# A change to a kernel

A Trainium2 kernel in Tile. Each change is traced through the code before it is run; then its result is given, and at the end why.

## The inputs

From the reference program:

~~~python
kernel_name = 'mk_hybrid_d1_jaxref_r4_4eb8dd'
~~~

The reference program's inputs, by name, type and shape:

~~~text
L0_attn_a_x: float32 [4, 1024, 256]
L0_attn_a_Wq: float32 [256, 256]
L0_attn_a_Wk: float32 [256, 256]
L0_attn_a_Wv: float32 [256, 256]
L0_attn_a_Wo: float32 [256, 256]
L0_attn_b_w_qkv: float32 [768, 256]
L0_attn_b_w_fc: float32 [256, 256]
L0_attn_b_b_fc: float32 [256]
L0_attn_b_gamma: float32 [256]
L0_attn_b_beta: float32 [256]
L0_ffn_norm_scale: float32 [256]
L0_ffn_gate_w: float32 [256, 8]
L0_ffn_gate_b: float32 [8]
L0_ffn_mlp1_w: float32 [8, 256, 1024]
L0_ffn_mlp1_b: float32 [8, 1024]
L0_ffn_mlp2_w: float32 [8, 512, 256]
L0_ffn_mlp2_b: float32 [8, 256]
~~~

## The kernel

This version passes the check below. Parts that the changes do not touch are left out, as marked.

~~~python
from contextlib import ExitStack
import concourse.bass as bass
import concourse.tile as tile
from concourse import mybir
from concourse.masks import make_identity
from concourse._compat import with_exitstack
F32 = mybir.dt.float32
F32R = mybir.dt.float32r
BF16 = mybir.dt.bfloat16
I32 = mybir.dt.int32
AF = mybir.ActivationFunctionType
ALU = mybir.AluOpType
AX = mybir.AxisListType
ET = mybir.EngineType
PSUM = bass.MemoryType.PSUM
DRAM = bass.MemoryType.DRAM
P = 128
EPS = 1e-5
MASKED = -(2.0**100)
D = 256
KC = 2
E = 8
I = 512
NI = I // P
RB = 2
BLK = RB * P
META = 5
ROW = D + META
BATCH_REGS = 4
class Lanes:
    def __init__(self):
        self.lanes = {}
    def add(self, lane, gen, parts, slots):
        self.lanes.setdefault(lane, []).append([gen, parts / slots, 0.0])
    def slot(self):
        for tasks in list(self.lanes.values()):
            if tasks:
                tasks[0][2] += tasks[0][1]
                while tasks and tasks[0][2] > 0.0:
                    parts = next(tasks[0][0], "end")
                    if parts == "end":
                        tasks.pop(0)
                    else:
                        tasks[0][2] -= parts or 1
    def finish(self, lane):
# ... lines 46 to 53 stand in the diff
    def tile(self, *a, **k):
        self.n += 1
        return self.pools[self.n % len(self.pools)].tile(*a, **k)
class Net:
    ROUTE_PARTS = 60
    EARLY, EARLY_TILES = 12, 6
    def __init__(self, ctx, tc, T, args):
        self.tc, self.nc, self.args = tc, tc.nc, args
        self.T = T
        self.NTT = T // 512
        self.CAP = T
        self.NBLK = 2 * T // BLK + E - 1
        self.USUAL = 2 * T // BLK + E // 2
        nc = tc.nc
        self.const = const = ctx.enter_context(tc.tile_pool(name="const", bufs=1))
        self.dram = ctx.enter_context(tc.tile_pool(name="dram", bufs=1, space=DRAM))
        ident = self.ident = const.tile([P, P], F32, tag="ident", name="ident")
        make_identity(nc, ident)
        self.neghalf = const.tile([P, 8], F32, tag="neghalf", name="neghalf")
        nc.gpsimd.memset(self.neghalf, -0.5)
    def moe_setup(self, early):
        nc, const, dram, T = self.nc, self.const, self.dram, self.T
        a = self.args
        self.ones_h = const.tile([P, P], BF16, tag="ones_h", name="ones_h")
        nc.gpsimd.memset(self.ones_h, 1.0)
        self.before_h = const.tile([P, P], BF16, tag="before_h", name="before_h")
        nc.gpsimd.memset(self.before_h, 1.0)
        nc.gpsimd.affine_select(
            out=self.before_h, in_=self.before_h, compare_op=ALU.is_gt, fill=0.0, base=0,
            pattern=[[1, P]], channel_multiplier=-1,
        )
        self.rank = const.tile([P, E], F32, tag="rank", name="rank")
        nc.gpsimd.iota(
            self.rank, pattern=[[-1, E]], base=E, channel_multiplier=0,
            allow_small_or_imprecise_dtypes=True,
        )
        self.region = const.tile([P, E], F32, tag="region", name="region")
        nc.gpsimd.iota(
            self.region, pattern=[[self.CAP + BLK, E]], base=0, channel_multiplier=0,
            allow_small_or_imprecise_dtypes=True,
# ... lines 94 to 168 left out
    def route(self, r, tt, xt, pool, ps, ps_tag, alone=False, later=None):
# ... lines 170 to 225 left out
        if alone:
            pg = ps.tile([P, NS, E], F32, tag=ps_tag, name=f"pg_{nm}")
            for i in range(NS):
                normalised(i, (nc.vector, nc.scalar)[i % 2])
            for i in range(NS):
                pt = ps.tile([P, KC, P], F32, tag=ps_tag, name=f"ptu_{nm}_{i}")
# ... lines 232 to 236 left out
        else:
# ... lines 238 to 242 left out
            for kc in range(KC):
                pt = ps.tile([P, NS, P], F32, tag=ps_tag, name=f"ptu_{nm}_{kc}")
# ... lines 245 to 250 left out
            pg = ps.tile([P, NS, E], F32, tag=ps_tag, name=f"pg_{nm}")
# ... lines 252 to 293 left out
        pr = ps.tile([P, NS + 1, E], F32, tag=ps_tag, name=f"pr_{nm}")
# ... lines 295 to 315 left out
        def send():
            for k in range(2):
                for i in range(NS):
# ... lines 319 to 324 left out
                    if tt >= self.EARLY_TILES:
                        self.tc.add_to_no_dep_group(f"late{r}", s.ins)
                    yield
        if tt == self.EARLY_TILES - 1:
            yield from self.early_table(r, pool, ps, ps_tag)
        if later:
            later(send())
        else:
            yield from send()
    def table_entries(self, r, ps, ps_tag, lo, rank, row):
# ... lines 335 to 337 left out
        pe = ps.tile([P, P], F32, tag=ps_tag, name=f"pe_tab_{r}{lo}")
        nc.tensor.matmul(pe, rank.to_broadcast([P, P]), self.ident, start=True, stop=True)
        nc.vector.tensor_copy(tabe[:, lo:hi], pe[:, : hi - lo])
        pt = ps.tile([1, P], F32, tag=ps_tag, name=f"pt_tab_{r}{lo}")
# ... lines 342 to 346 left out
    def places(self, small, nb, order, skip):
        nc = self.nc
        cum, end, done, tab = small("cum", [E, E]), small("end", [E]), small("done", [E]), small("tab", [2])
        nc.vector.tensor_tensor(cum, order, nb.unsqueeze(1).to_broadcast([P, E, E]), ALU.mult)
        nc.vector.tensor_reduce(out=end, in_=cum, axis=AX.X, op=ALU.add)
        nc.vector.tensor_scalar(done, end, self.blk, None, ALU.is_le)
        nc.vector.tensor_reduce(out=tab[:, 0:1], in_=done, axis=AX.X, op=ALU.add)
        nc.vector.tensor_tensor(done, skip, done, ALU.mult)
        nc.vector.tensor_reduce(out=tab[:, 1:2], in_=done, axis=AX.X, op=ALU.add)
        nc.vector.scalar_tensor_tensor(tab[:, 1:2], self.blk, float(BLK), tab[:, 1:2], ALU.mult, ALU.add)
        return end, tab
    def early_table(self, r, pool, ps, ps_tag):
# ... lines 359 to 371 left out
        end, tab = self.places(small, nb, self.downto, skip)
# ... lines 373 to 377 left out
        self.table_entries(r, ps, ps_tag, 0, rank, tab[:, 1:2])
# ... lines 379 to 383 left out
        nc.vector.tensor_tensor(first, end, nb, ALU.subtract)
        nc.vector.tensor_scalar(first, first, float(self.EARLY), None, ALU.min)
        self.gone = gone = small("gone", [E])
        nc.vector.tensor_scalar(gone, end, float(self.EARLY), None, ALU.min)
# ... lines 388 to 390 left out
    def table(self, r, pool, ps, ps_tag):
# ... lines 392 to 400 left out
        )[1]
        for e in range(E):
            s = nc.sync.dma_start(out=self.slots[r][bass.ds(regs[e], BLK), :], in_=self.pads)
            self.tc.declare_no_dep(s.ins, group=f"sl{r}", reason="rows that no token has")
            for group in ("sl", "late"):
                self.tc.add_to_no_dep_group(f"{group}{r}", s.ins)
        gone = self.gone
        cnt, nb, nbi = small("cnt", [E]), small("nb", [E]), small("nbi", [E], I32)
        nc.vector.tensor_tensor(cnt, self.base, self.region, ALU.subtract)
        nc.vector.scalar_tensor_tensor(cnt, cnt, float(BLK - 1), gone, ALU.add, ALU.subtract)
        nc.vector.tensor_copy(nbi, cnt)
        nc.vector.tensor_scalar(nbi, nbi, BLK.bit_length() - 1, None, ALU.logical_shift_right)
        nc.vector.tensor_copy(nb, nbi)
        skip = small("skip", [E])
        nc.vector.tensor_scalar(skip, nb, -float(BLK), float(self.CAP + BLK), ALU.mult, ALU.add)
        nc.vector.tensor_tensor(skip, skip, gone, ALU.subtract)
        nc.vector.tensor_tensor(skip[:, : E - 1], skip[:, : E - 1], gone[:, 1:], ALU.add)
        end, tab = self.places(small, nb, self.upto, skip)
        nc.vector.tensor_scalar(
            tab[:, 1:2], tab[:, 1:2], gone[:, 0:1], float(E * (self.CAP + BLK)), ALU.add, ALU.min
        )
        rank = small("rank", [1])
        nc.vector.tensor_scalar(tab[:, 0:1], tab[:, 0:1], float(E - 1), None, ALU.min)
        nc.vector.tensor_scalar(rank, tab[:, 0:1], -1.0, float(E), ALU.mult, ALU.add)
        self.table_entries(r, ps, ps_tag, self.EARLY, rank, tab[:, 1:2])
        nc.vector.tensor_scalar(
            tabi[:, 0, self.NBLK : self.NBLK + 1], end[0:1, E - 1 : E], float(self.EARLY), None, ALU.add
        )
    def expert_weights(self, ctx):
        n = len(self.w1)
        pool = ctx.enter_context(self.tc.tile_pool(name=f"w{n}", bufs=1, side="right"))
        self.w1.append(pool.tile([P, 2, KC, 2 * I], F32R, tag="w1", name=f"w1_{n}"))
        self.w2.append(pool.tile([P, 2, NI, D], F32R, tag="w2", name=f"w2_{n}"))
    def first_weights(self):
        for n in range(len(self.w1)):
            for layer in range(2):
                self.load_weights(n, layer, slice(E - 1, E))
    def load_weights(self, n, layer, e):
        into, src = ((self.w1, self.w1s), (self.w2, self.w2s))[layer]
        self.nc.sync.dma_start(
# ... lines 441 to 447 stand in the diff
        p4 = ctx.enter_context(tc.tile_pool(name=f"e{r}_4", bufs=4))
        ps_h = ctx.enter_context(tc.tile_pool(name=f"e{r}_ph", bufs=3, space=PSUM))
        ps_t = ctx.enter_context(tc.tile_pool(name=f"e{r}_pt", bufs=2, space=PSUM))
        ps_y = ctx.enter_context(tc.tile_pool(name=f"e{r}_py", bufs=1, space=PSUM))
        NH = NI // 2
        st = [dict() for _ in range(self.NBLK)]
        regs = {}
        def load_regs(i, name, row, engines, hi):
            if i % BATCH_REGS == 0:
                n = min(BATCH_REGS, self.NBLK - i)
                regs[name] = nc.values_load_multi_w_load_instructions(
                    tabi[0:1, row, i : i + n], engines=engines, min_val=0, max_val=hi,
                    skip_runtime_bounds_check_because="the table is made with this bound",
                )[1]
            return regs[name][i % BATCH_REGS]
        def load(i):
            s = st[i]
            row = load_regs(i, "row", 1, [ET.SP], E * (self.CAP + BLK))
            s["x"] = p4.tile([P, RB, ROW], F32, tag="x", bufs=8, name=f"x_{r}_{i}")
            d = nc.sync.dma_start(
                out=s["x"], in_=self.slots[r][bass.ds(row, BLK), :].rearrange("(p j) c -> p j c", j=RB)
            )
            if i < self.EARLY:
                tc.declare_no_dep(d.ins, group=f"late{r}", reason="rows of the tiles before")
        def load_w(i, layer):
            e = load_regs(i, f"e_sp{layer}", 0, [ET.SP], E - 1)
            new = load_regs(i, f"new{layer}", 2, [ET.SP], E - 1)
            with tc.If(new > 0):
                self.load_weights(i % 2, layer, bass.ds(e, 1))
            if layer:
                b2 = st[i]["b2"] = p4.tile([P, D], F32, tag="b2", name=f"b2_{r}_{i}")
                nc.sync.dma_start(
                    out=b2, in_=self.args["b2"][bass.ds(e, 1)].rearrange("a d -> (a d)").partition_broadcast(P)
                )
        def transpose_x(i):
            s = st[i]
            pt = s["pt"] = ps_t.tile([P, KC, BLK], F32, tag="xT", name=f"pxT_{r}_{i}")
            for kc in range(KC):
                for j in range(RB):
                    nc.tensor.transpose(
# ... lines 488 to 507 left out
        def layer1(i, hf, g):
            s = st[i]
            w1 = self.w1[i % 2]
            ph = s["ph", hf, g] = ps_h.tile([P, NH, BLK], F32, tag="h", name=f"ph_{r}_{i}_{hf}{g}")
            for n in range(NH):
                c = g * I + (hf * NH + n) * P
# ... lines 514 to 519 left out
        def bias(i, hf, g):
            s = st[i]
            if g == 0:
                s["gl", hf] = p2.tile([P, 2, NH, BLK], F32, tag="gl", name=f"gl_{r}_{i}_{hf}")
            gl, ph = s["gl", hf], s["ph", hf, g]
            for n in range(NH):
                b1 = s["b1"][:, g, hf * NH + n : hf * NH + n + 1]
# ... lines 527 to 530 left out
        def gate(i, hf):
            s = st[i]
            gl = s["gl", hf]
            sig = s["sig", hf] = p2.tile([P, NH, BLK], F32, tag="sig", name=f"sig_{r}_{i}_{hf}")
# ... lines 535 to 540 left out
        def split_h(i, hf):
            s = st[i]
            gl = s["gl", hf]
            hT = s["hT", hf] = p2.tile([P, 2, NH, BLK], F32R, tag=f"hT{hf}", name=f"hT_{r}_{i}_{hf}")
            nc.scalar.copy(hT[:, 0], gl[:, 1])
            nc.vector.tensor_tensor(hT[:, 1], gl[:, 1], hT[:, 0].bitcast(F32), ALU.subtract)
        def layer2(i):
            s = st[i]
            py = s["py"] = ps_y.tile([P, RB, D], F32, tag="y", name=f"py_{r}_{i}")
            for j in range(RB):
                for hf in range(2):
                    todo = [(hx, hw, n) for hx, hw in ((0, 0), (0, 1), (1, 0)) for n in range(NH)]
                    for m, (hx, hw, n) in enumerate(todo):
                        nc.tensor.matmul(
                            py[:, j], s["hT", hf][:, hx, n, j * P : (j + 1) * P],
                            self.w2[i % 2][:, hw, hf * NH + n, :],
                            start=(hf == 0 and m == 0), stop=(hf == 1 and m == len(todo) - 1),
                        )
        def weigh(i):
            s = st[i]
            y = s["y"] = p4.tile([P, RB, D], F32, tag="y", bufs=3, name=f"y_{r}_{i}")
            nc.vector.tensor_tensor(y, s["py"], s["b2"].unsqueeze(1).to_broadcast([P, RB, D]), ALU.add)
        def scale(i):
            s = st[i]
            for j in range(RB):
                nc.scalar.mul(s["y"][:, j], s["y"][:, j], s["w"][:, j, 0:1])
        def store(i):
            s = st[i]
            for j in range(RB):
                d = nc.gpsimd.indirect_dma_start(
                    out=self.acc[r],
                    out_offset=bass.IndirectOffsetOnAxis(ap=s["x"][:, j, D : D + 1].bitcast(I32), axis=0),
                    in_=s["y"][:, j], in_offset=None, compute_op=ALU.add, bounds_check=self.T - 1, oob_is_err=False,
                )
                tc.declare_no_dep(d.ins, group=f"y{r}_{i}", reason="different rows of one block")
                tc.add_to_no_dep_group(f"y{r}_{i}", d.ins)
                if i < self.EARLY:
                    tc.declare_no_dep(d.ins, group=f"late_acc{r}", reason="tokens of the tiles before")
            st[i] = None
        AHEAD = 6
        def go(lo, hi):
            for i in range(lo, min(lo + AHEAD, hi)):
                load(i)
                if i == lo + 2:
                    for j in range(lo, lo + 2):
                        load_w(j, 0)
                        load_w(j, 1)
            for s in range(lo - 2, hi + 2):
                if lo + AHEAD <= s + AHEAD < hi:
                    load(s + AHEAD)
                up, now, prev = lo <= s + 2 < hi, lo <= s + 1 < hi, lo <= s < hi
                if up:
                    transpose_x(s + 2)
                if lo <= s - 1 < hi:
                    weigh(s - 1)
                if up:
# ... lines 597 to 602 stand in the diff
                    scale(s - 1)
                    store(s - 1)
                if prev:
# ... lines 606 to 616 stand in the diff
                    layer1(s + 1, 1, 1)
                    bias(s + 1, 1, 1)
                    split_h(s + 1, 0)
                    if s + 3 < hi:
# ... lines 621 to 626 stand in the diff
        with tc.manual_schedule(engines={ET.PE, ET.DVE, ET.Activation}):
            go(0, USUAL)
            n_all = nc.values_load_multi_w_load_instructions(
                tabi[0:1, 0, self.NBLK : self.NBLK + 1], engines=list(mybir.ALL_ENGINES), min_val=0,
                max_val=self.NBLK, skip_runtime_bounds_check_because="no more blocks can be needed",
            )[1][0]
            with tc.If(n_all > USUAL):
                go(USUAL, self.NBLK)
    def attention_a(self, ctx, first, done, background, freed, last):
        nc, tc, a = self.nc, self.tc, self.args
        B, S, H, DK = 4, 1024, 16, 16
        HPG, NG, TB, NS = 4, 4, 512, 4
        NH, NT = S // TB, S // P
        main = ExitStack()
        def pool(name, bufs, ctx=main, **k):
            return ctx.enter_context(tc.tile_pool(name=name, bufs=bufs, **k))
        kept = pool("a_k", 2, ctx)
        ps_k = pool("a_ps_k", 2, ctx, space=PSUM)
        wp = pool("a_w", 1)
        p2 = pool("a_2", 2)
        pe = pool("a_es", 14)
        ps_s = pool("a_ps_s", 3, space=PSUM)
        ps_x = Banks(ps_k, pool("a_ps_x", 2, space=PSUM))
        ps_v = pool("a_ps_v", 1, space=PSUM)
        xs, res = {}, {}
        def load_x(into, tag, b, h):
            into[b, h] = (first if into is xs else kept).tile([P, NS, D], F32, tag=tag, bufs=2, name=f"{tag}_{b}_{h}")
            nc.sync.dma_start(
                out=into[b, h], in_=a["x"][b, h * TB : (h + 1) * TB, :].rearrange("(n p) d -> p n d", p=P)
            )
        w, raw = {}, {}
        def load_w(name):
            w[name] = (kept if name == "wo" else first).tile([P, 2, KC, D], F32R, tag=name, bufs=1, name=f"{name}_sb")
            raw[name] = pe.tile([P, KC, D], F32, tag="es", name=f"{name}_raw")
            nc.scalar.dma_start(out=raw[name], in_=a[name])
        def split_w(name):
            nc.scalar.copy(w[name][:, 0], raw[name])
            nc.gpsimd.tensor_tensor(w[name][:, 1], raw[name], w[name][:, 0].bitcast(F32), ALU.subtract)
        ROWS, MX, ALL = 64, 48, 52
        K_SLOTS, Q_SLOTS = 3, 4
# ... lines 667 to 676 left out
        def make_k():
            i = len(k_slots)
            k_slots.append(wp.tile([P, 2, S], F32R, tag=f"k{i}", name=f"kp{i}"))
            for hh in range(2):
                nc.scalar.activation(
                    k_slots[i][:, hh, :].rearrange("p (h t) -> p h t", h=NH),
                    zero.unsqueeze(1).to_broadcast([P, NH, TB]), AF.Identity, bias=kone[:, hh : hh + 1],
# ... lines 684 to 705 left out
        nm_dram = self.dram.tile([B * NG * NH, 8, TB], F32R, tag="nm_dram", name="nm_dram")
# ... lines 707 to 747 left out
        def turn(b, h, how):
            xn = xs.pop((b, h))
            nm = f"a{b}_{h}"
            xT = xTs[b, h] = kept.tile([P, 2, KC, TB], F32R, tag="xT", name=f"xT_{nm}")
            for kc in range(KC):
                pt = ps_x.tile([P, NS, P], F32, tag="x", name=f"pt_{nm}_{kc}")
# ... lines 754 to 757 left out
        def project(b, h, j, mc, how):
# ... lines 759 to 761 left out
            pp = ps_x.tile([P, TB], F32, tag="x", name=f"pp_{nm}")
# ... lines 763 to 774 left out
        def prepare(b):
            for h in range(NH):
# ... lines 777 to 779 left out
            for h in range(NH):
                yield from turn(b, h, "")
                if b + 1 < B:
# ... lines 783 to 786 left out
        def prepare_v(b, h):
            xT = xTs.pop((b, h))
            nm = f"a{b}_{h}"
            for i2 in range(NS // 2):
                pv = ps_x.tile([P, 2, D], F32, tag="x", name=f"pv_{nm}_{i2}")
# ... lines 792 to 803 left out
        def load_k(n, h=None, queue=None):
            for half in range(NH) if h is None else (h,):
                held["k", n % K_SLOTS, half] = n
            b, g = divmod(n, NG)
            t = slice(0, S) if h is None else slice(h * TB, h * TB + TB)
            src = scratch[b][0, g * HPG : (g + 1) * HPG, :, t].rearrange("(hh par) r t -> par r hh t", par=2)
# ... lines 810 to 815 left out
        def load_q(u, queue=None):
            held["q", u % Q_SLOTS] = u
            b, g, half = units[u]
            src = scratch[b][1, g * HPG : (g + 1) * HPG, :, half * TB : (half + 1) * TB].rearrange(
# ... lines 820 to 830 left out
        def slots(u, b, g, half):
            n = b * NG + g
            assert held["q", u % Q_SLOTS] == u and all(held["k", n % K_SLOTS, h] == n for h in range(half + 1))
            return q_slots[u % Q_SLOTS], k_slots[n % K_SLOTS]
        def maxima(u, b, g, half):
            q, k = slots(u, b, g, half)
            mx = p2.tile([P, NS, 2, 2], F32, tag="mx", name=f"mx_{u}")
            if half:
                first = p2.tile([P, NS, 2, 2], F32, tag="first", name=f"first_{u}")
            left = MAXIMA[half]
            for q4 in range(NS):
                slots(u, b, g, half)
                n = (q4 + 1) * P
                qs = slice(q4 * P, (q4 + 1) * P)
                for par in range(2):
                    for hh in range(2):
                        if half:
                            pm = ps_x.tile([P, TB], F32, tag="x", name=f"pm_{u}_{q4}_{par}{hh}_0")
# ... lines 849 to 856 left out
                        if at == 0:
                            pd = ps_x.tile([P, pack, TB // pack], F32, tag="x", name=f"pm_{u}_{q4}_{par}{hh}_1")
                        nc.tensor.matmul(
                            pd[:, at, :n], q[:, 2 * par + hh, qs], k[:, hh, half * TB : half * TB + n],
# ... lines 861 to 875 left out
            if half:
# ... lines 877 to 883 left out
            after.append(lambda: spread_maxima(u, b, g, half, nm2))
            yield
        def spread_maxima(u, b, g, half, nm2):
            q = q_slots[u % Q_SLOTS]
            ready.add(u)
            pn = ps_x.tile([8 * NS, P], F32, tag="x", name=f"pn_{u}")
# ... lines 890 to 904 left out
        def scores(u, b, g, half, kb, j):
            q, k = slots(u, b, g, half)
            hh, par = divmod(j, 2)
            q0 = half * TB
# ... lines 909 to 930 left out
        def values(u, b, g, half, kb, es):
            if kb == 0:
                avs[u] = ps_v.tile([P, TB], F32, tag="v", name=f"av_{u}")
            lo = max(kb * P - half * TB, 0)
            nkb = (half + 1) * NS
            for j in range(HPG):
                v0 = (HPG * g + j) * (DK + 1)
                with (tc.high_priority(200) if j else ExitStack()):
                    mm = nc.tensor.matmul(
                        avs[u][32 * j : 32 * j + 32, lo:], v_augs[b % 2][:, kb, v0 : v0 + 32],
                        es[j], start=(kb == 0), stop=(kb == nkb - 1),
                    )
                if j == 0:
                    for name in es_by[u, kb]:
                        tc.add_manual_dep(mm.ins, name, mybir.DependencyInfo(mybir.DependencyClass.Sync, mybir.DependencyReason.DATA), reason="the heads' products run at once")
            if kb == nkb - 1:
                oT = p2.tile([P, TB], F32, tag="oT", name=f"oT_{u}")
                nc.scalar.copy(oT, avs.pop(u))
                after.append(lambda: normalise(u, b, g, half, oT))
        def normalise(u, b, g, half, oT):
            po = ps_x.tile([P, NS, HPG, 32], F32, tag="x", name=f"po_{u}")
            for q4 in range(NS):
                nc.tensor.transpose(
                    po[:, q4, :, :].rearrange("p j c -> p (j c)"), oT[:, q4 * P : (q4 + 1) * P], self.ident
                )
            rden = p2.tile([P, NS, HPG], F32, tag="rden", name=f"rden_{u}")
            nc.vector.reciprocal(rden, po[:, :, :, DK])
            gd = HPG * DK
            if g == 0:
                o_tok[b, half] = kept.tile([P, NS, D], F32, tag="o_tok", name=f"o_tok_{b}_{half}")
            nc.vector.tensor_tensor(
                o_tok[b, half][:, :, g * gd : (g + 1) * gd].rearrange("p n (j c) -> p n j c", c=DK),
                po[:, :, :, 0:DK], rden.unsqueeze(3).to_broadcast([P, NS, HPG, DK]), ALU.mult,
            )
            if g == NG - 1:
                side.add("finish", finish(b, half), 17, 40)
        def finish(b, half):
            nm = f"o{b}_{half}"
            ps = ps_x if b < B - 1 else ps_k
            for _ in range(4):
                yield
            oT = kept.tile([P, 2, KC, TB], F32R, tag="xT", name=f"oT2_{nm}")
            for kc in range(KC):
                pt = ps.tile([P, NS, P], F32, tag="x", name=f"pt_{nm}_{kc}")
                for i in range(NS):
                    nc.tensor.transpose(
                        pt[:, i, :], o_tok[b, half][:, i, kc * P : (kc + 1) * P], self.ident
                    )
                split(oT[:, :, kc, :], pt.rearrange("p n t -> p (n t)"), f"{nm}_{kc}", "fast" if b == B - 1 else "")
                yield
            for _ in range(2):
                yield
            for i2 in range(NS // 2):
                py = ps.tile([P, 2, D], F32, tag="x", name=f"py_{nm}_{i2}")
                for i in range(2):
                    t = 2 * i2 + i
                    yield from passes(
                        py[:, i, :], lambda l, kc: oT[:, l, kc, t * P : (t + 1) * P],
                        lambda r, kc: w["wo"][:, r, kc, :], 3,
                    )
                x2 = res[b, half][:, 2 * i2 : 2 * i2 + 2, :]
                nc.vector.tensor_tensor(x2, py, x2, ALU.add)
            side.add(
                "route", done(b, half, res.pop((b, half)), ps, send), self.ROUTE_PARTS - 8, HPG * STEPS // NH - 8
            )
            yield
        def send(gen):
            side.add("send", gen, 8, SEND)
        SEND = 64
        units = [(b, g, h) for b in range(B) for g in range(NG) for h in range(NH)]
        units[-2], units[-3] = units[-3], units[-2]
        UB = NG * NH
        STEPS = UB * NS * 3 // 2
        SLOT_AT = 30
        side = Lanes()
        LEAD = 40
        after = []
        def flush():
            now, after[:] = after[:], []
            for f in now:
                f()
        chunks = (x for u, unit in enumerate(units) for x in maxima(u, *unit))
        made = 0
        ready = set()
        done_by = [sum(MAXIMA[h] for _, _, h in units[: u + 1]) for u in range(len(units))]
        def ahead(n):
            nonlocal made
            while made < n and next(chunks, "end") != "end":
                made += 1
        for b in range(B):
            scratch[b] = self.dram.tile([2, H, ALL - DK, S], F32R, tag=f"qk{b}", name=f"qk_{b}")
        def zero_rows(b, queue):
            for h in range(NH):
                queue.dma_start(
                    out=scratch[b][1, :, 2 * DK :, h * TB : (h + 1) * TB].rearrange("h r t -> r h t").bitcast(F32),
                    in_=zero[0 : ALL - 3 * DK, :].unsqueeze(1).to_broadcast([ALL - 3 * DK, H, TB]),
                )
        def run(*gens):
            for gen in gens:
                for _ in gen:
                    pass
        def start():
            for h in range(NH):
                load_x(xs, "x", 0, h)
            for name in ("wk", "wq", "wv", "wo"):
                load_w(name)
            nc.vector.memset(zero, 0.0)
            make_kone()
            for _ in range(2):
                make_q(nc.vector.tensor_copy)
            zero_rows(0, nc.scalar)
            run(norm(0, 0))
# ... lines 1043 to 1065 left out
            for h in range(NH):
# ... lines 1067 to 1076 left out
        late = []
        step = 0
        with tc.manual_schedule():
            start()
        side.add("prepare", prepare_v(0, 1), 8, 8)
        for u, unit in enumerate(units):
            b, g, half = unit
# ... lines 1084 to 1086 left out
            if g == 2 + half:
                load_x(res, "res", b, half)
            n = b * NG + g + 2
            if half == 0 and n < B * NG and n % NG:
                load_k(n)
            if u + 3 < len(units) and (u + 3) % UB:
                load_q(u + 3)
            for kb in range(NS * (half + 1)):
                at = step % STEPS
                if at == 4 and b == 0:
                    for h in range(NH):
                        load_x(xs, "x", 1, h)
                if at == (2 if b else 10) and b + 1 < B:
                    zero_rows(b + 1, nc.gpsimd)
                    side.add("prepare", prepare(b + 1), NH * (NORM + 14) + 2, HPG * (SLOT_AT - at) - 2)
                if at == SLOT_AT and b + 1 < B:
                    side.finish("prepare")
                    load_k(NG * (b + 1))
                    load_q(UB * (b + 1))
                    for h in range(NH):
                        side.add("prepare", prepare_v(b + 1, h), 8, HPG * (STEPS - SLOT_AT) // NH - 1)
                if at == SLOT_AT and b == 0:
                    side.add("background", *background())
                if at == 0 and b:
                    side.finish("prepare")
                if at == 0 and b == B - 1:
                    side.finish("background")
                    freed()
                now, after[:] = after[:], []
                es = []
                for j in range(HPG):
                    es.append(scores(u, *unit, kb, j))
                    if j % 2:
                        t = step + j / HPG
                        ahead(min(int(sum(MAXIMA) * t / (3 * NS)) + LEAD, 7 * t + 14))
                    side.slot()
                for f in now:
                    f()
                late.append((u, *unit, kb, es))
                if len(late) > 2:
                    values(*late.pop(0))
                step += 1
        while late:
            values(*late.pop(0))
# ... lines 1131 to 1139 stand in the diff
        TB, NS = 512, 4
        NH = S // TB
        def pool(ctx, name, bufs, **k):
            return ctx.enter_context(tc.tile_pool(name=name, bufs=bufs, **k))
        wp = pool(tail, "b_w", 1)
        px = pool(tail, "b_x", 8)
        pt1 = pool(tail, "b_t", 2)
        ph = pool(head, "b_h", 2, side="right")
        ps_k = pool(tail, "b_ps_k", 2, space=PSUM)
        main = ExitStack()
        ps_s = pool(main, "b_ps_s", 2, space=PSUM)
        ps_x = Banks(ps_k, pool(main, "b_ps_x", 2, space=PSUM))
        m = ph.tile([P, 2, KC, D], F32R, tag="m", bufs=1, name="b_m")
        w2 = ph.tile([P, KC, D], F32, tag="w2", bufs=1, name="b_w2")
        vecs = {}
        def weights():
            qkv = ph.tile([P, 3 * KC, D], F32, tag="xT", name="b_qkv")
            nc.sync.dma_start(out=qkv, in_=a["wqkv"])
            fc = ph.tile([P, KC, D], F32, tag="qT", bufs=3, name="b_fc_w")
            nc.sync.dma_start(out=fc, in_=a["wfc"])
            for name in ("b_fc", "gamma", "beta"):
                vecs[name] = wp.tile([P, D], F32, tag=name, name=f"{name}_sb")
                nc.sync.dma_start(out=vecs[name], in_=a[name].partition_broadcast(P))
            for n, (l, r) in enumerate(((qkv[:, 0:KC], qkv[:, KC : 2 * KC]), (qkv[:, 2 * KC :], fc))):
                pw = ps_x.tile([P, KC, D], F32, tag="x", name=f"pw_{n}")
                for dc in range(KC):
                    for ec in range(KC):
                        nc.tensor.matmul(
                            pw[:, dc, :], l[:, ec, dc * P : (dc + 1) * P], r[:, ec, :],
                            start=(ec == 0), stop=(ec == KC - 1),
                        )
                if n == 0:
                    split(m, pw, "m", D**-0.5)
                else:
                    nc.scalar.copy(w2, pw)
        def split(dst, src, nm, scale=1.0, total=None):
            nc.scalar.activation(dst[:, 0], src, AF.Copy, scale=scale, accum_out=total)
            nc.vector.scalar_tensor_tensor(
                dst[:, 1], src, scale, dst[:, 0].bitcast(F32), ALU.mult, ALU.subtract
            )
# ... lines 1180 to 1200 left out
        def scaled(dst, src, nm):
            rs, nmr = norms.pop(nm)
# ... lines 1203 to 1217 left out
        def turn(b, h):
            nm = f"b{b}_{h}"
            xb = xbs[b, h]
            if h == 0:
                xTs[b] = ph.tile([P, 2, KC, S], F32R, tag="xT", name=f"xT_b{b}")
                sums[b] = pt1.tile([P, KC, NH], F32, tag="sums", name=f"sums_{b}")
            for kc in range(KC):
                pt = ps_x.tile([P, NS, P], F32, tag="x", name=f"pt_{nm}_{kc}")
# ... lines 1226 to 1232 left out
        def project(b, h):
            qT = qTs[b, h] = ph.tile([P, 2, KC, TB], F32R, tag="qT", bufs=3, name=f"qT_b{b}_{h}")
            t = slice(h * TB, (h + 1) * TB)
            for mc in range(KC):
                pp = ps_x.tile([P, TB], F32, tag="x", name=f"pp_b{b}_{h}_{mc}")
# ... lines 1238 to 1242 left out
        def values(b):
            col = pt1.tile([P, KC], F32, tag="col", name=f"xcol_{b}")
            nc.vector.tensor_tensor(col, sums[b][:, :, 0], sums[b][:, :, 1], ALU.add)
            yield 1
            pz = ps_x.tile([P, D], F32, tag="x", name=f"pz_{b}")
            for kc in range(KC):
                nc.tensor.matmul(
                    pz, col[:, kc : kc + 1].to_broadcast([P, P]), w2[:, kc, :], start=(kc == 0), stop=(kc == KC - 1)
                )
            zs[b] = pt1.tile([P, D], F32, tag="zs", name=f"zs_{b}")
            nc.vector.tensor_tensor(zs[b], pz, vecs["b_fc"], ALU.add)
            yield 1
        def prepare(b):
# ... lines 1256 to 1262 left out
            if b + 1 < B:
                for h in range(NH):
# ... lines 1265 to 1267 left out
            yield from values(b)
            if b + 1 < B:
                yield from stats(xs[b + 1, 0], f"x{b + 1}_0")
        PREPARE = 30
        exps = []
        def scores(b, h):
            den = pt1.tile([P, NS], F32, tag="den", name=f"den_{b}_{h}")
            for i in range(NS):
                sc = ps_s.tile([P, S], F32, tag="s", name=f"sc_{b}_{h}_{i}")
                nmax = pt1.tile([P, 1], F32, tag="nmax", bufs=4, name=f"nmax_{b}_{h}_{i}")
                for kh in range(NH):
                    t = slice(kh * TB, (kh + 1) * TB)
                    for n, _ in enumerate(passes(
                        sc[:, t], lambda l, kc: qTs[b, h][:, l, kc, i * P : (i + 1) * P], lambda r, kc: xTs[b][:, r, kc, t], 3
                    )):
                        if kh == 0 and n == 0:
                            numerators()
                        if kh == NH - 1 and n == 1:
                            nc.vector.tensor_reduce(out=nmax, in_=sc, axis=AX.X, op=ALU.max, negate=True)
                            exps.append((sc, nmax, den[:, i : i + 1]))
                        yield
            def total():
                numerators()
                rsum = pt1.tile([P, NS], F32, tag="rsum", name=f"rsum_{b}_{h}")
                nc.vector.reciprocal(rsum, den)
                nc.vector.tensor_tensor(rsum, rsum, den, ALU.mult)
                yield 1
                yield from finish(b, h, rsum)
            side.add("finish", total(), 16, SLOTS)
        def numerators():
            while exps:
                sc, nmax, den = exps.pop(0)
                nc.scalar.activation(sc, sc, AF.Exp, bias=nmax, accum_out=den)
        def finish(b, h, rsum):
            x, xb = xs.pop((b, h)), xbs.pop((b, h))
            for i in range(NS):
                nc.vector.scalar_tensor_tensor(
                    xb[:, i, :], zs[b], rsum[:, i : i + 1], xb[:, i, :], ALU.mult, ALU.add
                )
                yield 0.5
            yield from stats(xb, f"h{b}_{h}")
            yield from scaled(xb, xb, f"h{b}_{h}")
            nc.vector.tensor_tensor(xb, xb, bcast(vecs["gamma"]), ALU.mult)
            yield 3
            nc.vector.tensor_tensor(x, x, xb, ALU.add)
            yield 1
            side.add("route", done(b, h, x, ps_x if b < B - 1 else ps_k, send), ROUTE, SLOTS)
        def send(gen):
            side.add("send", gen, 8, SLOTS)
        ROUTE = self.ROUTE_PARTS - 8
        side = Lanes()
        SLOTS = 4 * NS
        for h in range(NH):
            load(0, h)
        for _ in stats(xs[0, 0], "x0_0"):
            pass
        weights()
        for _ in prepare(0):
            pass
        for b in range(B):
            if b + 1 < B:
                side.add("prepare", prepare(b + 1), PREPARE, NH * SLOTS)
            for h in range(NH):
                for _ in scores(b, h):
                    side.slot()
            side.finish("prepare")
# ... lines 1334 to 1342 stand in the diff
):
    nc = tc.nc
    B, S, _ = x.shape
    TB = 512
    NH = S // TB
    net = Net(
        ctx, tc, B * S,
        dict(
            x=x, wq=wq, wk=wk, wv=wv, wo=wo, wqkv=wqkv, wfc=wfc, b_fc=b_fc, gamma=gamma, beta=beta,
            norm_scale=norm_scale, gate_w=gate_w, gate_b=gate_b, w1=w1, b1=b1, w2=w2, b2=b2, out=out,
        ),
    )
    net.tables = {
        r: (
            net.const.tile([1, 3, net.NBLK + 1], I32, tag=f"tabi{r}", name=f"tabi_{r}"),
            net.const.tile([P, net.NBLK], F32, tag=f"tabe{r}", name=f"tabe_{r}"),
        )
        for r in "12"
    }
    def rows(t, b, h):
        t0 = b * S + h * TB
        return t[t0 : t0 + TB].rearrange("(n p) d -> p n d", p=P)
    with ExitStack() as c:
        first = ExitStack()
        fp = first.enter_context(tc.tile_pool(name="a_first", bufs=1, side="right"))
        net.moe_setup(fp)
        rp = c.enter_context(tc.tile_pool(name="rt1", bufs=1))
        net.route_start("1", rp)
        def freed():
# ... lines 1372 to 1378 stand in the diff
            lambda ps: net.table("1", rp, ps, "x"),
# ... lines 1380 to 1398 stand in the diff
    def chunked(w):
        return w.reshape(-1, P, w.shape[1]).transpose(1, 0, 2)
    E, D, F = a["ffn_mlp1_w"].shape
    NI = F // 2 // P
    w1 = a["ffn_mlp1_w"].reshape(E, D // P, P, F // 2, 2).transpose(0, 2, 1, 4, 3).reshape(E, P, D // P, F)
    b1 = a["ffn_mlp1_b"].reshape(E, NI, P, 2).transpose(2, 0, 3, 1)
    w2 = a["ffn_mlp2_w"].reshape(E, NI, P, D).transpose(0, 2, 1, 3)
    laid = {
        "x": a["attn_a_x"],
        "wq": chunked(a["attn_a_Wq"].T),
        "wk": chunked(a["attn_a_Wk"].T),
        "wv": chunked(a["attn_a_Wv"].T),
        "wo": chunked(a["attn_a_Wo"].T),
        "wqkv": chunked(a["attn_b_w_qkv"]),
        "wfc": chunked(a["attn_b_w_fc"].T),
        "b_fc": a["attn_b_b_fc"],
        "gamma": a["attn_b_gamma"],
        "beta": a["attn_b_beta"],
        "norm_scale": a["ffn_norm_scale"].reshape(-1, P).T,
        "gate_w": chunked(a["ffn_gate_w"]),
        "gate_b": a["ffn_gate_b"],
        "w1": w1,
        "b1": b1,
        "w2": w2,
        "b2": a["ffn_mlp2_b"],
    }
    return {k: np.ascontiguousarray(v) for k, v in laid.items()}
def kernel(**inputs):
    import concourse.bacc as _bacc
    from concourse.bass_utils import run_bass_kernel_spmd as _run
    nc = _bacc.Bacc("TRN2", target_bir_lowering=False, num_devices=1)
    arrays, args = {}, []
    for name, a in _laid_out(inputs).items():
        arrays[f"in_{name}_dram"] = a
        args.append(
            nc.dram_tensor(
                f"in_{name}_dram", a.shape, mybir.dt.from_np(a.dtype), kind="ExternalInput"
            ).ap()
        )
    shape = arrays["in_x_dram"].shape
# ... lines 1439 to 1443 left out
~~~

## The check

Each version is built for the chip and then run in the instruction-level simulator with its race detector on. The run must end, and the outputs must be finite and agree with the reference within bounds. A version can fail by a data race, a semaphore race, a deadlock, NaN or inf, wrong values, a read of memory that it has not written, or a refusal by the build. The simulator fills memory that was never written with NaN and refuses most reads of bytes that still belong to an earlier tile. Tile gives a tile its slot at its first write; tiles of one tag take their slots in the order in which the code first writes them, while other ready work may be reordered; a deadlock over slots is found when the kernel is built.

## Change 1, to the kernel above

~~~diff
--- before.py
+++ after.py
@@ -46,8 +46,12 @@
         for gen, _, _ in self.lanes.pop(lane, []):
             for _ in gen:
                 pass
-    def busy(self):
-        return any(self.lanes.values())
+    def step(self, lane):
+        tasks = self.lanes.get(lane)
+        while tasks and next(tasks[0][0], "end") == "end":
+            tasks.pop(0)
+    def busy(self, *lanes):
+        return any(self.lanes.get(lane) for lane in lanes)
 class Banks:
     def __init__(self, *pools):
         self.pools, self.n = pools, 0
@@ -441,7 +445,7 @@
             out=into[n].rearrange("p h k n -> p (h k n)").bitcast(F32),
             in_=src[e].rearrange("a p h k n -> p (a h k n)").bitcast(F32),
         )
-    def experts(self, ctx, r):
+    def experts(self, ctx, r, side):
         nc, tc = self.nc, self.tc
         tabi, tabe = self.tables[r]
         p2 = ctx.enter_context(tc.tile_pool(name=f"e{r}_2", bufs=2))
@@ -597,6 +601,7 @@
                     split_x(s + 2)
                 if now:
                     layer1(s + 1, 0, 0)
+                    side.step("send")
                     bias(s + 1, 0, 0)
                     gate(s + 1, 0)
                 if lo <= s - 1 < hi:
@@ -606,11 +611,13 @@
                     hidden(s, 1)
                 if now:
                     layer1(s + 1, 0, 1)
+                    side.step("send")
                     bias(s + 1, 0, 1)
                 if prev:
                     split_h(s, 1)
                 if now:
                     layer1(s + 1, 1, 0)
+                    side.step("send")
                     bias(s + 1, 1, 0)
                     gate(s + 1, 1)
                     hidden(s + 1, 0)
@@ -621,6 +628,7 @@
                         load_w(s + 3, 0)
                 if prev:
                     layer2(s)
+                    side.step("send")
                     if s + 2 < hi:
                         load_w(s + 2, 1)
         USUAL = self.USUAL
@@ -1131,9 +1139,10 @@
         while after:
             flush()
         main.close()
-        while side.busy():
-            side.slot()
+        for lane in ("finish", "route"):
+            side.finish(lane)
         last(ps_k)
+        return side
     def attention_b(self, head, tail, source, done, closed, last):
         nc, tc, a = self.nc, self.tc, self.args
         B, S = 4, 1024
@@ -1334,9 +1343,10 @@
         head.close()
         main.close()
         closed()
-        while side.busy():
-            side.slot()
+        for lane in ("finish", "route"):
+            side.finish(lane)
         last(ps_k)
+        return side
 @with_exitstack
 def hybrid_block_kernel(
     ctx: ExitStack, tc, x, wq, wk, wv, wo, wqkv, wfc, b_fc, gamma, beta, norm_scale, gate_w, gate_b, w1, b1, w2, b2, out
@@ -1372,7 +1382,7 @@
             first.close()
             net.expert_weights(ctx)
             net.first_weights()
-        net.attention_a(
+        side = net.attention_a(
             c, fp,
             lambda b, h, t, ps, later: net.route("1", b * NH + h, t, rp, ps, "x", (b, h) == (B - 1, NH - 1), later),
             lambda: (net.moe_prep(fp), net.PREP_PARTS, 4 * 96), freed,
@@ -1380,19 +1390,19 @@
         )
         net.expert_weights(ctx)
         with ExitStack() as e:
-            net.experts(e, "1")
+            net.experts(e, "1", side)
     head = ExitStack()
     with ExitStack() as c:
         rp = c.enter_context(tc.tile_pool(name="rt2", bufs=2))
         net.route_start("2", rp)
-        net.attention_b(
+        side = net.attention_b(
             head, c, lambda b, h, t: nc.sync.dma_start(out=t, in_=rows(net.acc["1"], b, h)),
             lambda b, h, t, ps, later: net.route("2", b * NH + h, t, rp, ps, "x", (b, h) == (B - 1, NH - 1), later),
             net.first_weights,
             lambda ps: net.table("2", rp, ps, "x"),
         )
         with ExitStack() as e:
-            net.experts(e, "2")
+            net.experts(e, "2", side)
 def _laid_out(inputs):
     import numpy as np
     a = {k.removeprefix("L0_"): np.asarray(v) for k, v in inputs.items()}
~~~

### Trace

1. Diff inventory.
- `Lanes`: `step(lane)` added, one `next` on a lane's first live generator. `busy` takes lane names and loses its callers.
- `experts(self, ctx, r, side)`: new argument.
- `go`: four `side.step("send")` calls, three under `if now:` and one under `if prev:`. They touch DRAM `slots[r]` and the row tiles that `send` reads.
- Tails of `attention_a` and `attention_b`: `while side.busy(): side.slot()` becomes `finish("finish")`, `finish("route")`, then `last(ps_k)` and `return side`. Whatever is left in lane `send` is traced later.
- Call sites: `side` is passed into `net.experts`.

2. `step` by hand. With `[[gen, rate, credit]]`, `next(tasks[0][0], "end")` runs to the next `yield`. `send` has `for k in range(2): for i in range(NS): ... yield`, so each step traces one DMA and a tile has 8. At the end the task is popped and the loop takes the next generator's first DMA in the same step. An absent lane gives `None` and the loop ends. No DMA is skipped here.

3. Order of the lanes at the tail. `finish("finish")` runs bodies that end in `side.add("route", ...)`; `finish("route")` then runs them, and `later(send())` adds to `send`. Lanes `prepare` and `background` are finished before (`if at == 0 and b == B - 1`, and `side.finish("prepare")` in the second block). Popping a lane before iterating is safe, since neither generator adds to its own lane. Nothing but `send` is left.

4. Lifetime of what `send` reads. `rp` is entered in `c`, and `with ExitStack() as e:` stands inside `c`, so `rt1` and `rt2` outlive the experts. The pools of the routed x (`kept` through `ctx`, `px` through `tail`) also belong to `c`. No pool closes under a deferred send.

5. Are the sends traced before the loads that need them? Blocks with `i >= EARLY` (12 and up) need every send. In `go(0, USUAL)`, s=-2 has neither `now` nor `prev`: 0 steps. s=-1 has `now`: 3. From s=0 on each trip has 4. `load(12)` is traced at the top of s=6, after 3 + 6*4 = 27 steps. Three tiles' sends are 24. So those loads still follow in trace order and receive their dependency on the sends.

6. Blocks 0 to 11 are different. Their load says `declare_no_dep(d.ins, group=f"late{r}", reason="rows of the tiles before")`. Sends join that group only under `if tt >= self.EARLY_TILES`, that is tiles 6 and 7. So early blocks may read rows of tiles 0 to 5, and those sends must be traced before `load(0)`. Question: can tile 5 still be in lane `send` when `experts` begins?

7. First attention. Tile 5 is (b=2, h=1). Batch 3 has 48 steps of 4 slots, 192 slots. Tile 5 needs 40 slots for finish, 4*48//2-8 = 88 for route and 64 for send: 192 as declared. `early_table` lengthens its route, while the flush of the last `values` delays its start by a few steps. This is tight: by the declared rates its last sends may also be left. The actual yield counts are in omitted lines, so this phase stays open.

8. Second attention, with `SLOTS = 4 * NS` = 16. `scores` yields once per part of `passes`; its `n == 1` branch issues the reduction over the completed `sc`, consistent with two parts, so 4*2*2 = 16 slots per (b,h).
- Tile 5 is (2,1). Its `total()` enters lane `finish` when its `scores` ends: 16 parts over 16 slots, occupying the slots of (3,0).
- Its route is added near the end of that: 52 parts over 16 slots, 3.25 a slot, occupying the slots of (3,1). For tt == 5 it also runs `yield from self.early_table(...)` before `later(send())`.
- Its send takes 8 parts over 16 slots, 0.5 a slot, and only starts then.

Declared work is 48 slots; only 32 remain after (2,1). Even with a finish or route several parts short, few of the 8 sends fit.

9. In the old tail, `while side.busy(): side.slot()` drained these sends before `last` and before `experts`. In the new tail nothing advances `send` until the first step at s=-1. So in pass "2" lane `send` holds the last send of tile 4, all of tile 5, tile 6 and tile 7: 25 DMAs.

10. Trace order inside `experts(e, "2", side)`. `for i in range(lo, min(lo + AHEAD, hi))` traces `load(0)` to `load(5)` before any step. At s=-1 three held sends are traced, tile 4's last and two of tile 5. At s=0 `load(6)` precedes four more (7 held sends in all). At s=1 `load(7)` precedes the eighth. So loads 0 to 5 precede every tile-5 send still held, and 6 and 7 precede some of them. Tile derives order from traced accesses: a write traced after a read gets write-after-read. The send is made to wait for the load, the reverse of what is needed.

11. Do these blocks contain tile-5 rows? `early_table` runs in tile 5's route, and tile 5 is outside `late`, which fits a table counting six tiles: 6*512*2 = 6144 rows, about 768 per expert, of which tile 5 supplies about the last 128. Early blocks follow `downto`, so blocks 0 to 7 cover roughly the first three experts' blocks, the last of each often reaching into tile 5's rows. The counting lines are omitted, so the exact rows depend on the draw; a hit is likely.

12. What is read there? The pads come from `table`, at `regs[e]` past the end of each expert, so they do not fill these rows. No printed line writes `slots["2"]` at tile-5 rows earlier. The simulator's fill is NaN, so the load of `s["x"]` reads NaN in the 256 features and in the meta columns.

13. Could slots bind earlier? `rt2` has `bufs=2` and three tiles' rows can now await sends. If the row tag has two slots, tile 7's row waits for tile 5's sends, which wait for loads 0 to 5. Those loads use early table entries and can be scheduled ahead, so no cycle is forced by the printed lines. The row tag's own `bufs` is omitted; a build deadlock stays possible but unproved.

14. Weighing. The late sends and blocks from 12 on are sound (step 5). The certain change is that tile 5's sends in the second pass move behind the first early loads, and they are outside the only group that excuses this. Since Tile orders the send after the load, it appears as a read of NaN fill and not as an unordered pair. NaN on the way is the forecast; wrong finite values or a slot deadlock are the lesser alternatives.

Verdict before the run: it produces NaN or inf (chance of passing: 14 in 100).

### Result

The version produced NaN or inf.

~~~text
NonfiniteError: slots1_106 has 3915 nan elements, 5.859375%
~~~

## Trying a fix

Step 10 found this order for pass "2"; `slots1_106` shows it in pass "1", left open by step 7. A block has 256*261 = 66816 elements; 3915 = 15*261, hence 15 unwritten rows, 5.859375%, likely one held tile-5 send's share. Both tails must trace early-tile sends first.

~~~diff
--- before.py
+++ after.py
@@ -1142,4 +1142,6 @@
         for lane in ("finish", "route"):
             side.finish(lane)
+        while len(side.lanes.get("send", ())) > self.NTT - self.EARLY_TILES:
+            side.step("send")
         last(ps_k)
         return side
@@ -1346,4 +1348,6 @@
         for lane in ("finish", "route"):
             side.finish(lane)
+        while len(side.lanes.get("send", ())) > self.NTT - self.EARLY_TILES:
+            side.step("send")
         last(ps_k)
         return side
~~~

Lane `send` is first in, first out, and 8 - 6 = 2 generators may stay, tiles 6 and 7. Every send of tiles 0 to 5 is then traced before `load(0)`. At most 16 sends remain, against 27 steps before `load(12)`. No tile is added. A race between late sends and early loads, or a fault in pass "2" hidden by the first message, remains possible; neither follows from the printed lines. Chance of passing: 85 in 100.

The patched version passed the check.

The patched version passed, which confirms that the held early-tile sends were the fault; it was not run on a chip. It cures the fault: tiles 6 and 7 stay deferred, save at most tile 6's first send, which the step that ends tile 5's generator also traces, and otherwise only the overlap of earlier leftovers with `experts` is given up. "likely one held tile-5 send's share" guesses at left-out lines; by declared rates all 8 may remain. The second tail's hunk was not tested alone.

## Why change 1 failed

The deciding rule is in the code: a load of a block below `EARLY` is safe only if every send of its rows is outside the `late` group and traced before it, since a load does not wait for a write traced after it. Before the change, the drain `while side.busy(): side.slot()` traced those sends in time. A chip would be harmed as well (not run): the load reads whatever HBM holds there, since the built program makes the send wait for the load.

The trace in hindsight. The forecast was right; steps 6 and 10 decided it.

Step 14 called the change certain only "in the second pass"; the message names the first pass. Step 7 called that phase "tight" and said only that tile 5's "last sends may also be left". It missed lane queueing: by declared rates tile 5's route waits for tile 4's, running from about slot 108 to 196 of batch 3's 192, so all 8 sends would remain.

Real yield counts are left out, so steps 7 and 8 rest on declared rates, and step 11 on omitted counting lines. The second-pass fault of steps 8 to 10 was not shown by itself; the patched version drains the early tiles in both passes. The build succeeded, which closes step 13's slot doubt.

To carry over. When background writes are deferred past a drain, check for each reader that every write whose rows it needs is traced before it, counting the queueing behind earlier tasks of the same lane; where a reader is exempted from waiting on some writes, check also that it needs none of their rows.
